# A change to a kernel

A Trainium2 kernel in raw Bass. Each change is traced through the code before it is run; then its result is given, and at the end why.

## The inputs

From the reference program:

~~~python
kernel_name = 'mk_pixart_seq_d4_seqx_r4_1579e8'
~~~

The reference program's inputs, by name, type and shape:

~~~text
x: float32 [2, 1024, 256]
cond_1024: float32 [2, 256]
ctx_1024: float32 [2, 77, 256]
mask_BxS2_bf1: bool [2, 77]
mask_SxS_bk0: bool [1024, 1024]
L0_xcond_w_ada: float32 [256, 2304]
L0_xcond_b_ada: float32 [2304]
L0_xcond_w_qkv: float32 [256, 768]
L0_xcond_b_qkv: float32 [768]
L0_xcond_w_so: float32 [256, 256]
L0_xcond_b_so: float32 [256]
L0_xcond_w_q: float32 [256, 256]
L0_xcond_b_q: float32 [256]
L0_xcond_w_kv: float32 [256, 512]
L0_xcond_b_kv: float32 [512]
L0_xcond_w_co: float32 [256, 256]
L0_xcond_b_co: float32 [256]
L0_xcond_w_m1: float32 [256, 2048]
L0_xcond_b_m1: float32 [2048]
L0_xcond_w_m2: float32 [1024, 256]
L0_xcond_b_m2: float32 [256]
L1_xcond_ln_gamma: float32 [256]
L1_xcond_ln_beta: float32 [256]
L1_xcond_Wq: float32 [256, 256]
L1_xcond_Wk: float32 [256, 256]
L1_xcond_Wv: float32 [256, 256]
L1_xcond_router_W: float32 [768, 3]
L1_xcond_router_b: float32 [3]
L1_xcond_e_w1: float32 [3, 768, 512]
L1_xcond_e_b1: float32 [3, 512]
L1_xcond_e_w2: float32 [3, 512, 256]
L1_xcond_e_b2: float32 [3, 256]
L1_xcond_gate_w1: float32 [768, 256]
L1_xcond_gate_b1: float32 [256]
L1_xcond_gate_w2: float32 [256, 256]
L1_xcond_gate_b2: float32 [256]
L1_xcond_out_w: float32 [256, 256]
L1_xcond_out_b: float32 [256]
L2_xcond_adaLN_W: float32 [256, 2304]
L2_xcond_adaLN_b: float32 [2304]
L2_xcond_norm1_w: float32 [256]
L2_xcond_qkv_W: float32 [256, 768]
L2_xcond_attn_out_W: float32 [256, 256]
L2_xcond_normc_w: float32 [256]
L2_xcond_cq_W: float32 [256, 256]
L2_xcond_ck_W: float32 [256, 256]
L2_xcond_cv_W: float32 [256, 256]
L2_xcond_co_W: float32 [256, 256]
L2_xcond_norm2_w: float32 [256]
L2_xcond_mlp_W1: float32 [256, 1024]
L2_xcond_mlp_b1: float32 [1024]
L2_xcond_mlp_W2: float32 [1024, 256]
L2_xcond_mlp_b2: float32 [256]
L3_xcond_W_mod: float32 [256, 1536]
L3_xcond_b_mod: float32 [1536]
L3_xcond_W_qkv: float32 [256, 768]
L3_xcond_b_qkv: float32 [768]
L3_xcond_W_proj: float32 [256, 256]
L3_xcond_b_proj: float32 [256]
L3_xcond_W_qc: float32 [256, 256]
L3_xcond_b_qc: float32 [256]
L3_xcond_W_kvc: float32 [256, 512]
L3_xcond_b_kvc: float32 [512]
L3_xcond_W_cproj: float32 [256, 256]
L3_xcond_b_cproj: float32 [256]
L3_xcond_W_mlp1: float32 [256, 1024]
L3_xcond_b_mlp1: float32 [1024]
L3_xcond_W_mlp2: float32 [1024, 256]
L3_xcond_b_mlp2: float32 [256]
~~~

## The kernel

This version passes the check below. Parts that the changes do not touch are left out, as marked.

~~~python
from contextlib import ExitStack
import numpy as np
import concourse.bass as bass
from concourse import mybir
F32 = mybir.dt.float32
BF16 = mybir.dt.bfloat16
U8 = mybir.dt.uint8
I32 = mybir.dt.int32
ALU = mybir.AluOpType
ACT = mybir.ActivationFunctionType
AX_X = mybir.AxisListType.X
P = 128
B = 2
S = 1024
# ... lines 15 to 20 left out
LC = 77
# ... lines 22 to 27 left out
TPB = BLK // P
# ... lines 29 to 39 left out
TAKEN = -3.0e38
# ... lines 41 to 59 left out
class Count:
    def __init__(self, sem, step=1):
        self.sem, self.step, self.value, self.at, self.final = sem, step, 0, {}, False
    def tick(self, key):
        self.value += self.step
        assert not self.final or self.at[key] == self.value, (self.sem.name, key)
        self.at[key] = self.value
        return self.sem, self.step
    def also(self, key, of):
        self.at[key] = self.at[of]
# ... lines 70 to 72 left out
    def latest(self):
# ... lines 74 to 78 left out
        self.ap, self.left = ap, free
# ... lines 80 to 84 left out
        self.aps, self.left, self.at, self.final = aps, [()] * len(aps), {}, False
    def take(self, i, key, *left):
        slot = Slot(self.aps[i], self.left[i])
        self.left[i] = left
        self.at[key] = slot
        return slot
# ... lines 91 to 93 left out
        self.left, self.final = [()] * len(self.aps), True
class Mute:
    def then_inc(self, *args):
        return self
    def wait_ge(self, *args):
        return self
# ... lines 100 to 107 left out
    def wait_ge(self, sem, value):
        assert value > 0
        if self.met.get(sem.name, 0) < value:
            self.met[sem.name] = value
            self.e.wait_ge(sem, value)
# ... lines 113 to 115 left out
class Stage:
    beats = 1
# ... lines 118 to 123 left out
    def pool(self, po):
        return iter(())
# ... lines 126 to 148 left out
def build_program(nc, a, out):
    with ExitStack() as ctx:
# ... lines 151 to 180 left out
        s_left = slots([r[:, 0:8 * LC].rearrange("p (a i n) -> p a i n", a=2, i=4) for r in topk_room])
        s_exp = slots([r[:, 8 * LC:12 * LC].rearrange("p (i n) -> p i n", i=4) for r in topk_room])
        top8 = slots([sb(f"top{i}", [P, 4, 3, 8]) for i in range(2)])
# ... lines 184 to 232 left out
        dense, turned = count("dense"), count("turned")
        probs, evac = count("probs"), count("evac")
        maxima, vec = count("maxima"), count("vec")
        pool_done = count("pool_done")
# ... lines 237 to 296 left out
        class Start(Stage):
# ... lines 298 to 309 left out
            def vector(self, ve):
# ... lines 311 to 315 left out
                ve.e.tensor_scalar(scondT[:, :, :], scondT[:, :, :], 0.5, 0.5, ALU.mult, ALU.add).then_inc(*vec.tick("sigmoid"))
                ve.wait_ge(*vec["sigmoid"])
                ve.e.tensor_tensor(scondT[:, :, :], scondT[:, :, :], condT[:, :, :], ALU.mult).then_inc(*vec.tick("silu"))
                for i, name in ((0, "L0_b_qkv"), (2, "L0_b_q"), (4, "L3_b_qkv"), (6, "L3_b_qc")):
                    c = COLS[name]
                    ve.e.tensor_scalar(bq[:, i:i + 2], cols[:, c:c + 2], 0.25, None, ALU.mult).then_inc(*vec.tick(("bq", i)))
                ve.e.tensor_scalar(half_cols[:, :], cols[:, :], 0.5, None, ALU.mult).then_inc(*vec.tick("half"))
                yield
            def scalar(self, ac):
                ac.wait_ge(*ld_cond["all"])
                ac.e.activation(scondT[:, :, :], condT[:, :, :], ACT.Tanh, scale=0.5).then_inc(*evac.tick("tanh_cond"))
                yield
            def pool(self, po):
                for i, (q, k) in enumerate(((q_buf[0], k_buf[0]), (q_buf[1], k_buf[1]), (window_q, window_k))):
                    if i:
                        po.wait_ge(*pool_done.latest)
                    po.e.memset(k[BIAS_ROW:STACK, :, :], -1.0).then_inc(*pool_done.tick(("k_rows", i, 0)))
                    po.wait_ge(*pool_done["k_rows", i, 0])
                    po.wait_ge(*pool_done.latest)
                    po.e.memset(k[BIAS_ROW:BIAS_ROW + 1, :, :], 0.0).then_inc(*pool_done.tick(("k_rows", i)))
                    po.wait_ge(*pool_done.latest)
                    po.e.memset(q[BIAS_ROW:BIAS_ROW + 1, :, :], 1.0).then_inc(*pool_done.tick(("q_rows", i)))
                po.wait_ge(*pool_done.latest)
                po.e.memset(V[:, :, :, D:DV], 1.0).then_inc(*pool_done.tick("V_ones"))
                po.wait_ge(*pool_done.latest)
                po.e.memset(V_high[:, :, :, D:DV], 1.0).then_inc(*pool_done.tick("V_high_ones"))
                for b in range(B):
                    po.wait_ge(*pool_done.latest)
                    po.e.memset(Vx[b][:, :, D:DV], 1.0).then_inc(*pool_done.tick(("Vx_ones", b)))
                    po.wait_ge(*pool_done.latest)
                    po.e.memset(kx_stack[b][BIAS_ROW:STACK, :, :], -1.0).then_inc(*pool_done.tick(("kx_rows", b, 0)))
                    po.wait_ge(*pool_done["kx_rows", b, 0])
                    po.wait_ge(*pool_done.latest)
                    po.e.memset(kx_stack[b][BIAS_ROW:BIAS_ROW + 1, :, :], 0.0).then_inc(*pool_done.tick(("kx_rows", b)))
                yield
# ... lines 351 to 357 left out
        class Mods(Stage):
# ... lines 359 to 443 left out
            def finish(self, ve, p, lo, hi):
                if self.name == "anchor":
                    if p == len(self.pieces) - 1:
                        ve.wait_ge(*vec[self.name, "copy", p])
                        ve.e.tensor_scalar(half_anchor[:, :, :], anchor1[:, :, :], 0.5, None, ALU.mult).then_inc(
                            *vec.tick("half_anchor"))
                    return
                for i, (_, sc) in enumerate(NORMS[self.name]):
# ... lines 452 to 458 left out
                    if self.name == "L2":
                        ve.wait_ge(*vec[self.name, "plus", i])
                        for c in range(CC):
                            col = COLS[("L2_n1", "L2_nc", "L2_n2")[i]] + c
                            ve.e.tensor_scalar(m[:, sc + c, :], m[:, sc + c, :], cols[:, col:col + 1], None, ALU.mult).then_inc(
# ... lines 464 to 474 left out
        def newton_step(ve, key, y, v, w, n):
            ve.e.tensor_tensor(w, y, y, ALU.mult).then_inc(*vec.tick((key, "root", n)))
            ve.wait_ge(*vec[key, "root", n])
            ve.e.scalar_tensor_tensor(out=w, in0=w, scalar=-0.5, in1=v, op0=ALU.mult, op1=ALU.mult).then_inc(
                *vec.tick((key, "root", n + 1)))
            ve.wait_ge(*vec[key, "root", n + 1])
            ve.e.scalar_tensor_tensor(out=y, in0=w, scalar=1.5, in1=y, op0=ALU.add, op1=ALU.mult).then_inc(
                *vec.tick((key, "root", n + 2)))
        def inverse_root(ve, key, y, room, var, eps):
# ... lines 484 to 489 left out
            ve.e.tensor_scalar(y.bitcast(I32), w.bitcast(I32), -1, ROOT_GUESS, ALU.mult, ALU.add).then_inc(
# ... lines 491 to 501 left out
        class Norm(Stage):
# ... lines 503 to 511 left out
            def vector(self, ve):
# ... lines 513 to 526 left out
                for t in self.tiles:
# ... lines 528 to 530 left out
                    ve.e.tensor_scalar(z.ap[:, 0:C], x[b][:, t, :], mv[b][:, t, 0:1], rstd[b][:, t:t + 1],
                                       ALU.subtract, ALU.mult).then_inc(*vec.tick((key, "z", t)))
# ... lines 533 to 555 left out
            def scalar(self, ac):
# ... lines 557 to 562 left out
                for t in self.tiles:
                    bl, i = divmod(t, TPB)
                    if i == TPB - 1:
                        ac.wait_ge(*turned[key, t])
                        for c in range(CC):
# ... lines 568 to 570 left out
                            for src, to, at, n in runs:
                                m = ac.e.activation(hT[b][:, to, c, at:at + n], banks[key, bl, c].ap[:, src:src + n], ACT.Identity,
                                                    scale=self.scale(c), bias=self.shift(c))
# ... lines 574 to 577 left out
        class Parts(Stage):
# ... lines 579 to 610 left out
            def scalar(self, ac):
# ... lines 612 to 614 left out
                for n, (c, bl) in enumerate(self.items):
# ... lines 616 to 620 left out
                    ac.e.activation(t.ap[:, :], banks[k].ap[:, :], ACT.Identity, scale=self.scale, bias=self.bias(c)).then_inc(
# ... lines 622 to 628 left out
            def pool(self, po):
                yield from rest(2 * self.pace)
                for c, bl in self.items:
                    if self.rope:
                        k = (self.key, c, bl)
                        t = work[k, "t"].ap[:, :]
                        po.wait_ge(*ld_rope["all"])
                        po.wait_ge(*vec[k, "shuffled"])
                        po.wait_ge(*pool_done.latest)
                        po.e.tensor_tensor(t, t, cosT, ALU.mult).then_inc(*pool_done.tick((k, "cos")))
                    yield from rest(2 * self.pace)
# ... lines 640 to 648 left out
            def split(self, ve, c, bl):
                k = (self.key, c, bl)
                t, p = work[k, "t"].ap[:, :], part_slots[k]
                if self.rope:
# ... lines 653 to 659 left out
                    ve.e.tensor_tensor(r.ap[:, :], r.ap[:, :], sinT, ALU.mult).then_inc(*vec.tick((k, "sin")))
# ... lines 661 to 745 left out
        class Attending(Stage):
# ... lines 747 to 750 left out
            def group(self, beat, lag, n):
                g, i = divmod(beat - self.lead - lag, self.period)
                return (g, i) if 0 <= g < self.groups and i < n else None
# ... lines 754 to 776 left out
            def finish_copy(self, ac, g):
# ... lines 778 to 781 left out
                ac.e.activation(f_slot.ap[:, :], banks[self.key, "pv", g].ap[:, :], ACT.Copy).then_inc(*evac.tick((self.key, "sum", g)))
# ... lines 783 to 789 left out
            def finish_out(self, ve, g):
# ... lines 791 to 800 left out
                for half in blocks_of(self.blk):
                    a0 = half * PAIR if self.blk is None else 0
                    ve.e.tensor_tensor(
                        o_view[self.b][:, half * TPB:(half + 1) * TPB, at:at + n * D].rearrange("p t (h d) -> p t h d", d=D),
                        v4[:, :, a0:a0 + n, 0:D], d.ap[:, :, a0:a0 + n].unsqueeze(3).to_broadcast([P, TPB, n, D]), ALU.mult).then_inc(
                        *vec.tick((self.key, "out", g, half)))
                    vec.also((self.key, "out", g), (self.key, "out", g, half))
        class Attention(Attending):
# ... lines 809 to 849 left out
            def sync(self, sp):
                for g in range(self.depth):
                    self.load(sp, g)
                for beat in range(self.beats):
                    if now := self.group(beat, self.rows_at + 2, 1):
# ... lines 855 to 863 left out
                    if now := self.group(beat, self.exp_at + self.n, 1):
# ... lines 865 to 867 left out
            def tensor(self, pe):
                turns = 0
                for beat in range(self.beats):
                    if now := self.group(beat, 0, self.n):
                        self.max_tile(pe, *now, turns)
                        turns += 1
                    if now := self.group(beat, self.rows_at + 1, 1):
# ... lines 875 to 882 left out
                    if now := self.group(beat, self.exp_at, self.n):
                        self.exp_tile(pe, *now)
                    if now := self.group(beat, self.pv_at, self.n):
                        if now[1] % 4 == 0:
                            self.pv(pe, now[0], now[1] // 4)
                    if now := self.group(beat, self.fin_at + self.late, 1):
                        g = now[0]
                        bank = banks.take(self.bank("max", turns), (self.key, "turn", g), (vec, (self.key, "out", g)))
# ... lines 891 to 893 left out
            def max_tile(self, pe, g, i, turn):
                bank = banks.take(self.bank("max", turn), (self.key, "max", g, i), (maxima, (self.key, g, i)))
# ... lines 896 to 914 left out
            def exp_tile(self, pe, g, i):
# ... lines 916 to 918 left out
                bank = banks.take(self.bank("exp", n), (self.key, "exp", g, i), (probs, (self.key, g, i)))
# ... lines 920 to 936 left out
            def pv(self, pe, g, kt):
# ... lines 938 to 946 left out
                for i in range(4 * kt, 4 * kt + 4):
# ... lines 948 to 950 left out
                    pe.wait_ge(*probs[self.key, g, i])
# ... lines 952 to 961 left out
            def scalar(self, ac):
                for beat in range(self.beats):
                    if now := self.group(beat, self.exp_at, self.n):
# ... lines 965 to 969 left out
                        ac.e.activation(p.ap[0:self.nk, :], banks[self.key, "exp", g, i].ap[0:self.nk, :], ACT.Exp).then_inc(
                            *probs.tick((self.key, g, i)))
                    if now := self.group(beat, self.fin_at, 1):
                        self.finish_copy(ac, now[0])
                    yield
            def vector(self, ve):
                for beat in range(self.beats):
                    if now := self.group(beat, self.fin_at + self.late + 1, 1):
                        self.finish_out(ve, now[0])
                    if now := self.group(beat, self.rows_at + 2, 1):
# ... lines 980 to 988 left out
                    if now := self.group(beat, 0, self.n):
                        self.max_of(ve, *now)
                    if now := self.group(beat, self.rows_at, 1):
# ... lines 992 to 1034 left out
        class TopK(Attending):
            lead, period, depth, lane, blk = 5, 16, 2, lane_a, None
            max_banks, exp_banks, pv_banks = (0, 1), (2, 3), (4,)
            def __init__(self, units, stacks_free):
                self.units, self.stacks_free = units, stacks_free
                self.groups = sum(u.groups for u in units)
                self.beats = self.lead + self.period * self.groups + 11
            def at(self, g):
                return self.units[g // 4], g % 4
# ... lines 1044 to 1048 left out
            def sync(self, sp):
                for g in range(self.depth):
                    self.load(sp, g)
                for beat in range(self.beats):
                    if now := self.group(beat, 14, 1):
# ... lines 1054 to 1056 left out
            def tensor(self, pe):
                turns = 0
                for beat in range(self.beats):
                    if now := self.group(beat, 0, 16):
                        if now[1] % 4 == 0:
                            self.scores(pe, *self.at(now[0]), now[1] // 4)
                    if now := self.group(beat, 7, 16):
                        if now[1] % 4 == 0:
                            self.turn(pe, *self.at(now[0]), now[1] // 4, turns)
                            turns += 1
                    if now := self.group(beat, 20, 1):
                        self.pv(pe, *self.at(now[0]))
                    if now := self.group(beat, 22, 1):
                        u, g = self.at(now[0])
                        bank = banks.take(self.bank("exp", turns), (u.key, "turn", g), (vec, (u.key, "out", g)))
                        u.finish_turn(pe, g, bank)
                        turns += 1
                    yield
# ... lines 1075 to 1081 stand in the diff
                pe.wait_ge(*ld_q[g % 2][u.key, g])
                for done, key in u.keys_ready:
                    pe.wait_ge(*done[key])
                q = of_four(q_stacks[u.key, g].ap)
                for i in range(TPB):
                    m = pe.e.matmul(bank.ap[:, i * LC:(i + 1) * LC], q[0:ROWS, n, i * P:(i + 1) * P],
                                    kx_stack[u.b][0:ROWS, g * u.heads + n, :], start=True, stop=True)
                m.then_inc(*max_scores.tick(k))
            def turn(self, pe, u, g, n, turns):
                k = (u.key, g, n)
                bank = banks.take(self.bank("exp", turns), (k, "turn"), (probs, (k, "turned")))
# ... lines 1093 to 1099 stand in the diff
            def pv(self, pe, u, g):
                bank = banks.take(4, (u.key, "pv", g), (evac, (u.key, "sum", g)))
                work.take(self.lane.work[6], (u.key, "sum", g), (turned, (u.key, "sum", g)))
                for f in bank.free:
                    pe.wait_ge(*f)
                for done, key in u.v_ready:
                    pe.wait_ge(*done[key])
                for n in range(4):
                    k = (u.key, g, n)
                    pe.wait_ge(*probs[k, "turned"])
# ... lines 1110 to 1112 left out
            def scalar(self, ac):
                for done, key in self.stacks_free:
                    ac.wait_ge(*done[key])
                for beat in range(self.beats):
                    if now := self.group(beat, 2, 16):
                        if now[1] % 4 == 0:
                            u, g = self.at(now[0])
# ... lines 1120 to 1126 stand in the diff
                    if now := self.group(beat, 7, 16):
                        if now[1] % 4 == 0:
                            u, g = self.at(now[0])
                            k = (u.key, g, now[1] // 4)
                            for f in work[k, "prob"].free:
                                ac.wait_ge(*f)
                            ac.wait_ge(*turned[k])
                            ac.e.activation(work[k, "prob"].ap[0:LC, :], banks[k, "turn"].ap[0:LC, :], ACT.Copy).then_inc(
                                *probs.tick((k, "turned")))
                    if now := self.group(beat, 21, 1):
# ... lines 1137 to 1139 left out
            def vector(self, ve):
                for done, key in self.stacks_free:
                    ve.wait_ge(*done[key])
                for beat in range(self.beats):
                    if now := self.group(beat, 1, 16):
                        u, g = self.at(now[0])
                        self.keep_16(ve, (u.key, g, now[1] // 4), now[1] // 4, now[1] % 4)
                    if now := self.group(beat, 23, 1):
# ... lines 1148 to 1153 stand in the diff
                if step == 0:
                    top = top8.take(n % 2, k, (probs, (k, TPB - 1)))
                    for f in top.free:
                        ve.wait_ge(*f)
# ... lines 1158 to 1165 stand in the diff
                        ve.e.max(top8[k].ap[:, i, 1, :], left[:, 0, i, :]).then_inc(*vec.tick((k, "top", 1, i)))
                else:
                    turn = step // 2
                    for f in s_left[k].free:
                        ve.wait_ge(*f)
                    for i in range(TPB):
                        ve.wait_ge(*vec[k, "top", turn, i])
# ... lines 1173 to 1184 stand in the diff
                for done, key in self.row_free:
                    sp.wait_ge(*done[key])
                if self.gate is not None:
                    n, at = self.gate
                    sp.wait_ge(*st_mod[n])
                    sp.e.dma_start(tmc[r][:, 0, :], rows_dram[n][b, at:at + C].partition_broadcast(P)).then_inc(
# ... lines 1191 to 1195 left out
            def pre_add(self, po):
# ... lines 1197 to 1200 left out
                if self.gate is not None:
                    po.wait_ge(*pool_done.latest)
                    po.e.tensor_tensor(tmc[r][:, 1, :], tmc[r][:, 1, :], tmc[r][:, 0, :], ALU.mult).then_inc(
                        *pool_done.tick((self.key, "row")))
                    po.wait_ge(*pool_done[self.key, "row"])
                for t in self.tiles:
                    po.wait_ge(*vec[self.norm.key, "z", t])
                    po.wait_ge(*pool_done.latest)
# ... lines 1209 to 1212 left out
            def rows_left(self):
                left = []
                if self.gate is not None:
                    left.append((vec, (self.key, "y", self.tiles[-1] - 1)))
                if self.bias is not None:
                    left.append((pool_done, (self.key, "pre", self.tiles[-1])))
                return left
            def add_vector(self, ve, tp, bank, y):
# ... lines 1221 to 1231 left out
                ve.e.tensor_tensor(y.ap[:, :].rearrange("p (t f) -> p t f", t=2), src, tmc[r][:, 0:1, :].to_broadcast([P, 2, C]),
                                   ALU.mult).then_inc(*vec.tick((self.key, "y", tp)))
            def add_pool(self, po, tp, y):
# ... lines 1235 to 1240 left out
                po.wait_ge(*pool_done.latest)
# ... lines 1242 to 1249 left out
        class OutProject(Adding):
            def __init__(self, lane, b, name, wname, attn, norm, gate, bias, row_free, roll=False, blk=None, r=None):
# ... lines 1252 to 1254 left out
                if roll:
                    self.steps = [("turn", bl, c) for bl in range(NB) for c in range(CC)]
                    self.steps += [("pair", tp, i) for tp in range(0, NT, 2) for i in range(2)]
                else:
                    self.steps = []
                    for bl in blocks_of(blk):
                        self.steps += [("turn", bl, c) for c in range(CC)]
                        self.steps += [("pair", bl * TPB + tp, i) for tp in range(0, TPB, 2) for i in range(2)]
                self.beats = len(self.steps) + 2
            def pool(self, po):
                self.pre_add(po)
                yield
                for what, tp, i in self.steps:
                    yield
                    if what == "pair" and i == 1 and self.gate is not None:
                        self.add_pool(po, tp, work[self.key, "y", tp])
            def tensor(self, pe):
# ... lines 1272 to 1274 left out
                for what, at, i in self.steps:
                    if what == "turn":
# ... lines 1277 to 1311 left out
            def scalar(self, ac):
                for what, bl, c in self.steps:
                    if what == "turn":
# ... lines 1315 to 1319 left out
                        for to, src, at, n in runs:
                            for f in work[self.key, to, c].free:
                                ac.wait_ge(*f)
                            m = ac.e.activation(work[self.key, to, c].ap[:, at:at + n], banks[k].ap[:, src:src + n], ACT.Copy)
# ... lines 1324 to 1331 left out
        class Mlp(Adding):
            def __init__(self, lane, b, name, norm, gated_unit, gate, bias, row_free, blk=None, r=None):
# ... lines 1334 to 1341 left out
                self.beats = (len(self.blocks) * self.nj + 1) * self.per + 3
            def at(self, beat):
                n, i = divmod(beat, self.per)
                return (self.blocks[n // self.nj], n % self.nj, i) if 0 <= n < len(self.blocks) * self.nj else (0, 0, None)
# ... lines 1346 to 1348 left out
            def pool(self, po):
                self.pre_add(po)
                for beat in range(self.beats):
                    bl, j, i = self.at(beat - self.per)
                    if j == self.nj - 1 and i == self.per - 1:
                        for tp in (bl * TPB, bl * TPB + 2):
                            self.add_pool(po, tp, work[self.key, "y", tp])
                    yield
            def tensor(self, pe):
# ... lines 1358 to 1361 left out
                for beat in range(self.beats):
# ... lines 1363 to 1404 left out
            def scalar(self, ac):
                for beat in range(self.beats):
                    bl, j, i = self.at(beat)
                    key = (self.key, bl, j, 0)
                    if i == 1:
# ... lines 1410 to 1415 left out
                        if self.gated_unit:
                            ac.e.activation(act.ap[:, :], banks[key].ap[:, :], ACT.Tanh, scale=0.5, bias=half).then_inc(
# ... lines 1418 to 1423 left out
                        ac.e.activation(hid.ap[:, :], banks[key].ap[:, :], ACT.Identity, scale=0.5, bias=half).then_inc(
                            *evac.tick((key, "half")))
                    if i == 3 and not self.gated_unit:
                        act = work[key, "act"].ap[:, :]
                        ac.wait_ge(*vec[key, "cubic"])
                        ac.e.activation(act, act, ACT.Tanh, scale=float(2 * 0.044715 * np.sqrt(2 / np.pi))).then_inc(
                            *evac.tick((key, "tanh")))
                    yield
            def vector(self, ve):
                for beat in range(self.beats):
                    bl, j, i = self.at(beat)
                    if i == 2:
                        key = (self.key, bl, j, 0)
                        act, hid = work[key, "act"].ap[:, :], work[key, "hid"].ap[:, :]
                        if self.gated_unit:
                            ve.wait_ge(*evac[key, "half"])
                            ve.e.scalar_tensor_tensor(out=hid, in0=act, scalar=1.0, in1=hid, op0=ALU.add, op1=ALU.mult).then_inc(
                                *vec.tick((key, "silu")))
                        else:
                            ve.wait_ge(*evac[key, "half"])
                            ve.e.scalar_tensor_tensor(out=act, in0=act, scalar=1 / 0.044715, in1=hid, op0=ALU.add, op1=ALU.mult).then_inc(
                                *vec.tick((key, "cubic")))
                    if i == 5 and self.gated_unit:
# ... lines 1447 to 1450 left out
                        ve.e.scalar_tensor_tensor(out=hid, in0=banks[key].ap[:, :], scalar=cols[:, self.c1 + 8 + j:self.c1 + 9 + j],
                                                  in1=hid, op0=ALU.add, op1=ALU.mult).then_inc(*vec.tick((key, "hid")))
                    bl, j, i = self.at(beat - self.per)
                    if i == 0 and not self.gated_unit:
# ... lines 1455 to 1457 left out
                        ve.e.scalar_tensor_tensor(out=hid, in0=act, scalar=1.0, in1=hid, op0=ALU.add, op1=ALU.mult).then_inc(
# ... lines 1459 to 1464 left out
        class Context(Stage):
# ... lines 1466 to 1510 left out
            def scalar(self, ac):
                for c in range(CC):
# ... lines 1513 to 1520 left out
                    for dst, event in ((t.ap[:, 0:B * LC], "t"), (p.ap[:, 0, 0:B * LC], "p0")):
                        ac.e.activation(dst, banks[k].ap[:, 0:B * LC], ACT.Identity, scale=1.0, bias=bias).then_inc(
                            *evac.tick((k, event)))
                    yield
            def vector(self, ve):
                n = B * LC
                for b in range(B):
                    if self.masked:
                        ve.wait_ge(*ld_const["all"])
                        ve.e.tensor_scalar(kx_row[b][:, :], key_u8[:, b, :], 1.0, -MASKED, ALU.subtract, ALU.mult).then_inc(
# ... lines 1531 to 1555 left out
            def pool(self, po):
                if self.rows_pool:
                    for b in range(B):
                        for done, key in self.kx_free[b]:
                            po.wait_ge(*done[key])
                        po.wait_ge(*pool_done.latest)
                        po.e.memset(kx_stack[b][BIAS_ROW:BIAS_ROW + 1, :, :], 0.0).then_inc(*pool_done.tick((self.key, "rows", b)))
                yield
# ... lines 1564 to 1599 left out
        class ContextNorm(Stage):
            beats = 3
# ... lines 1602 to 1626 left out
            def vector(self, ve):
                yield
                for b in range(B):
# ... lines 1630 to 1639 left out
                    ve.e.tensor_scalar(z, z, cst[b][:, 6:7], cst[b][:, 9:10], ALU.subtract, ALU.mult).then_inc(*vec.tick((k, "z")))
                yield
            def scalar(self, ac):
# ... lines 1643 to 1646 left out
                for b in range(B):
                    ac.wait_ge(*turned["ctx_norm", b])
                    ac.e.activation(ctxT[:, :, b, :], banks["ctx_norm", b].ap[:, 0:CC * LC].rearrange("p (c l) -> p c l", c=CC),
                                    ACT.Copy).then_inc(*evac.tick(("ctx_norm", b)))
                yield
        class Mask(Stage):
            beats = 10
# ... lines 1654 to 1664 left out
            def vector(self, ve):
                yield
                ve.wait_ge(*ld_mask["mask"])
                for i in range(NT):
                    yield
                    ve.e.tensor_scalar(mask_bias[:, i, :], mask_u8[:, i, :], 1.0, -MASKED, ALU.subtract, ALU.mult).then_inc(
# ... lines 1671 to 1673 left out
        class QueryRows(Stage):
            def __init__(self, after):
                self.after = after
            def pool(self, po):
                for done, key in self.after:
                    po.wait_ge(*done[key])
                for i in range(2):
                    po.wait_ge(*pool_done.latest)
                    po.e.memset(xq_stacks.aps[i][BIAS_ROW:BIAS_ROW + 1, :, :], 1.0).then_inc(*pool_done.tick(("xq_rows", i)))
                yield
        class KeyRows(Stage):
            def __init__(self, name, keys, queries, after):
                self.name, self.keys, self.queries, self.after = name, keys, queries, after
            def pool(self, po):
                for done, key in self.after:
                    po.wait_ge(*done[key])
                for i, k in enumerate(self.keys):
                    po.wait_ge(*pool_done.latest)
                    po.e.memset(k[BIAS_ROW:STACK, :, :], -1.0).then_inc(*pool_done.tick((self.name, i, 0)))
                    po.wait_ge(*pool_done[self.name, i, 0])
                    po.wait_ge(*pool_done.latest)
                    po.e.memset(k[BIAS_ROW:BIAS_ROW + 1, :, :], 0.0).then_inc(*pool_done.tick((self.name, i, 1)))
                    pool_done.also((self.name, i), (self.name, i, 1))
                for i, q in enumerate(self.queries):
                    po.wait_ge(*pool_done.latest)
                    po.e.memset(q[BIAS_ROW:BIAS_ROW + 1, :, :], 1.0).then_inc(*pool_done.tick((self.name, i, 2)))
                    pool_done.also((self.name, i), (self.name, i, 2))
                yield
        class Ones(Stage):
            def __init__(self, name, v, after):
                self.name, self.v, self.after = name, v, after
            def pool(self, po):
                for done, key in self.after:
                    po.wait_ge(*done[key])
                po.wait_ge(*pool_done.latest)
                po.e.memset(self.v[:, :, :, D:DV], 1.0).then_inc(*pool_done.tick(self.name))
                yield
        class Prototypes(Stage):
            beats = 13
# ... lines 1713 to 1723 left out
            def tensor(self, pe):
# ... lines 1725 to 1754 left out
                turn = 1
# ... lines 1756 to 1765 left out
            def scalar(self, ac):
                n = B * LC
                yield
                for i, (key, done, width) in enumerate((("wq", turned, CC * C), ("k", dense, CC * n), ("v", dense, CC * n))):
# ... lines 1770 to 1772 left out
                    ac.e.activation(self.room(i)[:, 0:width], banks["proto", key].ap[:, 0:width], ACT.Copy).then_inc(
# ... lines 1774 to 1776 left out
                ac.e.activation(wq_k1.rearrange("p c b l -> p (c b l)"), banks["proto", "scores"].ap[:, 0:CC * n], ACT.Copy).then_inc(
                    *evac.tick(("proto", "scores")))
                for name, width in self.wide:
                    yield
                    ac.wait_ge(*dense["proto", name])
                    for b in range(B):
                        ac.e.activation(wt[name][0:LC, CC + b, :], banks["proto", (name, b)].ap[0:LC, 0:width], ACT.Copy).then_inc(
# ... lines 1784 to 1786 left out
        class Experts(Adding):
# ... lines 1788 to 1819 left out
            def tensor(self, pe):
# ... lines 1821 to 1887 left out
                for n in range(E * self.nj + 1):
                    ex, j = divmod(n, self.nj)
# ... lines 1890 to 1953 left out
            def down(self, pe, ex, j, pair):
                key = self.key
                if j == 0:
# ... lines 1957 to 1959 left out
                    pe.wait_ge(*ld_w[f"L1w2_{ex}"][f"L1w2_{ex}"])
                pe.wait_ge(*vec[(key, ex, j), "hid"])
# ... lines 1962 to 1966 left out
                if pair:
                    m.then_inc(*dense.tick(((key, ex, j), "down")))
                else:
                    m.then_inc(*dense.tick(((key, ex, j), "down", 0)))
            def silu_scalar(self, ac, k2, col):
# ... lines 1972 to 1977 left out
                ac.e.activation(act.ap[:, :], banks[k2].ap[:, :], ACT.Tanh, scale=0.5, bias=bias).then_inc(*evac.tick((k2, "act")))
                for f in hid.free:
                    ac.wait_ge(*f)
                ac.e.activation(hid.ap[:, :], banks[k2].ap[:, :], ACT.Identity, scale=0.5, bias=bias).then_inc(*evac.tick((k2, "half")))
            def silu_vector(self, ve, k2):
                act, hid = work[k2, "act"].ap[:, :], work[k2, "hid"].ap[:, :]
                ve.wait_ge(*evac[k2, "half"])
                ve.e.scalar_tensor_tensor(out=hid, in0=act, scalar=1.0, in1=hid, op0=ALU.add, op1=ALU.mult).then_inc(*vec.tick((k2, "hid")))
            def scalar(self, ac):
# ... lines 1987 to 1991 left out
                ac.e.activation(w4, w4, ACT.Exp, scale=float(C) ** -0.5).then_inc(*evac.tick((key, "w", "exp")))
# ... lines 1993 to 1998 left out
                ac.e.activation(wT.ap[0:LC, :], banks[key, "w"].ap[0:LC, :], ACT.Copy).then_inc(*evac.tick((key, "w")))
# ... lines 2000 to 2010 left out
                ac.e.activation(prow[:, :, :], prow[:, :, :], ACT.Exp, scale=1.0).then_inc(*evac.tick((key, "p", "exp")))
# ... lines 2012 to 2017 left out
                ac.e.activation(pT.ap[0:E, :], banks[key, "p"].ap[0:E, :], ACT.Copy).then_inc(*evac.tick((key, "p")))
# ... lines 2019 to 2021 left out
                for tp in range(0, TPB, 2):
                    ac.wait_ge(*dense[key, "bias", tp])
                    ac.e.activation(routed[:, tp:tp + 2, :], banks[key, ("bias", tp)].ap[:, :].rearrange("p (t f) -> p t f", t=2),
                                    ACT.Copy).then_inc(*evac.tick((key, "bias", tp)))
                yield
                for n in range(E * self.nj + 1):
                    yield from rest(2)
                    if n < E * self.nj:
                        ex, j = divmod(n, self.nj)
# ... lines 2031 to 2037 left out
                for c in range(CC):
# ... lines 2039 to 2042 left out
                    ac.e.activation(rT.ap[:, :], banks[key, "rT", c].ap[:, :], ACT.Copy).then_inc(*evac.tick((key, "rT", c)))
                    yield
                for tp in range(0, TPB, 2):
# ... lines 2046 to 2049 left out
                    ac.e.activation(y, y, ACT.Tanh, scale=0.5).then_inc(*evac.tick((key, "y", tp)))
                    yield
                    yield
            def softmax(self, ve, what, src, dst, n, mx, sm):
# ... lines 2054 to 2063 left out
                ve.e.tensor_tensor(dst, dst, sm.unsqueeze(2).to_broadcast([P, TPB, n]), ALU.mult).then_inc(*vec.tick((key, what, "soft")))
            def vector(self, ve):
# ... lines 2066 to 2081 left out
                for n in range(E * self.nj + 1):
                    ex, j = divmod(n, self.nj)
# ... lines 2084 to 2087 left out
                    if n and j == 0:
                        for i in range(TPB):
                            if i == 0:
                                ve.wait_ge(*dense[(key, ex - 1, self.nj - 1), "down", 0])
                            if i == 2:
                                ve.wait_ge(*dense[(key, ex - 1, self.nj - 1), "down"])
                            if ex == 1:
                                ve.wait_ge(*evac[key, "bias", 2])
                            else:
                                ve.wait_ge(*vec[key, "routed", ex - 2, i])
                            ve.e.scalar_tensor_tensor(
                                out=routed[:, i, :], in0=banks[key, "acc", ex - 1, i // 2].ap[:, (i % 2) * C:(i % 2 + 1) * C],
                                scalar=prow[:, i, ex - 1:ex], in1=routed[:, i, :], op0=ALU.mult, op1=ALU.add).then_inc(
                                *vec.tick((key, "routed", ex - 1, i)))
# ... lines 2102 to 2109 left out
                for tp in range(0, TPB, 2):
# ... lines 2111 to 2126 left out
                    ve.e.tensor_scalar(y, y, 0.5, 0.5, ALU.mult, ALU.add).then_inc(*vec.tick((key, "sigmoid", tp)))
                    ve.wait_ge(*vec[key, "sigmoid", tp])
                    ve.wait_ge(*vec[key, "o", tp, "b"])
                    ve.e.tensor_tensor(y, r, y, ALU.mult).then_inc(*vec.tick((key, "out", tp)))
            def pool(self, po):
                yield from rest(self.beats - 1)
                for tp in range(0, TPB, 2):
                    t = self.bl * TPB + tp
                    po.wait_ge(*vec[self.norm.key, "z", t + 1])
                    po.wait_ge(*vec[self.key, "out", tp])
                    xt = x[self.b][:, t:t + 2, :]
                    po.wait_ge(*pool_done.latest)
                    po.e.tensor_tensor(xt, xt, work[self.key, "y", tp].ap[:, :].rearrange("p (t f) -> p t f", t=2), ALU.add).then_inc(
                        *pool_done.tick((self.key, "x", t)))
                yield
# ... lines 2142 to 2201 left out
        prototypes, before = Prototypes(lane_d), None
        last_win = [(exp_scores, (S_[1]["win"].key, 7, 3))]
        for b in range(B):
            st, rows = S_[b], S_[b]["rows"]
            in_lane = (lane_d, lane_a)[b]
            for bl in range(NB):
                top = st["topk", bl] = TopKBlock(b, bl, st["xq"], context0, [(dense, (st["xq"].key, 1, bl))])
                co = st["co", bl] = OutProject(in_lane, b, "L0co", "L0co", top, st["n2"], ("L0", 5 * C), a["L0_b_co"], rows, blk=bl)
# ... lines 2210 to 2304 left out
        load_l2so = Load(["L2so"], (dense, (two_["so"].key, NT - 2)))
        load_l2q = Load(["L2q"], (dense, (two_["xq"].key, 1, 1)))
        load_l2kv = Load(["L2k", "L2v"], (dense, (context0.key, "v", B - 1)))
        load_l2co = Load(["L2co"], (dense, (two_["co", 1].key, NT - 2)))
        after_l1 = [(dense, (two_["e", 1].key, "o", 2)), (dense, (two_["e", 1].key, "g", 2)), (dense, (two_["e", 1].key, "all"))]
        load_l2m = Load(["L2m1", "L2m2"], *after_l1)
        load_l3 = Load(["L3qkv", "L3so", "L3q", "L3kv", "L3co"], *after_l1)
# ... lines 2312 to 2318 stand in the diff
        third = KeyRows("third", [third_k], [third_q], [(exp_scores, (two_["self2"].key, 7, 31)), (maxima, (two_["self2"].key, 7, 31))])
        query_rows = QueryRows([(vec, ((two_["q2"].key, 1, 1), "sum"))])
        v_high2 = Ones("V_high_ones2", V_high, after_l1)
        v_late = Ones("V_late_ones", V_late, [(dense, (two_["co2"].key, NT - 2))])
        phases = [
            ([], [Start(mods["L0"])]),
# ... lines 2325 to 2331 left out
            ([topk_rest], of(0, ("co", 0), ("n3", 0), ("mlp", 0)) + [prototypes]
             + of(0, ("e", 0, "n"), ("e", 0)) + [early(0, ("co", 1))] + of(0, ("co", 1), ("n3", 1), ("mlp", 1)),
             [Rest(1), load_l1, load_l1m, Rest(3 * (load_l1.beats + load_l1m.beats))]),
# ... lines 2335 to 2346 left out
        def tensor_program(pe):
            for lanes in phases:
                weave(*[[(s.tensor(pe), s.beats) for s in lane] for lane in lanes])
        def vector_program(ve):
            for lanes in phases:
                weave(*[[(s.vector(ve), s.beats) for s in lane] for lane in lanes])
        def scalar_program(ac):
            for lanes in phases:
                weave(*[[(s.scalar(ac), s.beats) for s in lane] for lane in lanes])
        def pool_program(po):
            for lanes in phases:
                weave(*[[(s.pool(po), s.beats) for s in lane] for lane in lanes])
        def sync_program(sp):
            for lanes in phases:
                weave(*[[(s.sync(sp), s.beats) for s in lane] for lane in lanes])
# ... lines 2362 to 2406 left out
~~~

## The check

Each version is built for the chip and then run in the instruction-level simulator with its race detector on. The run must end, and the outputs must be finite and agree with the reference within bounds. A version can fail by a data race, a semaphore race, a deadlock, NaN or inf, wrong values, a read of memory that it has not written, or a refusal by the build. The simulator fills memory that was never written with NaN and refuses most reads of bytes that still belong to an earlier tile.

## Change 1, to the kernel above

~~~diff
--- before.py
+++ after.py
@@ -1075,7 +1075,7 @@
             def scores(self, pe, u, g, n):
                 k = (u.key, g, n)
                 bank = banks.take(self.bank("max", n), k, (probs, (k, TPB - 1)), (vec, (k, "left", 0, TPB - 1)))
-                s_left.take(n % 2, k, (vec, (k, "kept")))
+                s_left.take(n % 2, k, (pool_done, (k, "kept")))
                 s_exp.take(n % 2, k, (turned, k))
                 for f in bank.free:
                     pe.wait_ge(*f)
@@ -1093,7 +1093,7 @@
                 work.take(self.lane.work[(g * 4 + n) % 6], (k, "prob"), (pv_sums, k))
                 for f in bank.free:
                     pe.wait_ge(*f)
-                pe.wait_ge(*vec[k, "kept"])
+                pe.wait_ge(*pool_done[k, "kept"])
                 for i in range(TPB):
                     m = pe.e.transpose(bank.ap[0:LC, i * P:(i + 1) * P], s_exp[k].ap[:, i, :], ident[:, :])
                 m.then_inc(*turned.tick(k))
@@ -1120,7 +1120,10 @@
                             k = (u.key, g, now[1] // 4)
                             for f in s_exp[k].free:
                                 ac.wait_ge(*f)
-                            ac.wait_ge(*vec[k, "left", 0, TPB - 1])
+                            ac.wait_ge(*vec[k, "top", 0, TPB - 1])
+                            ac.e.activation(top8[k].ap[:, :, 2, 0:1], top8[k].ap[:, :, 0, 0:1], ACT.Copy, scale=-1.0).then_inc(
+                                *probs.tick((k, "low")))
+                            ac.wait_ge(*probs[k, "low"])
                             for i in range(TPB):
                                 ac.e.activation(s_exp[k].ap[:, i, :], banks[k].ap[:, i * LC:(i + 1) * LC], ACT.Exp,
                                                 bias=top8[k].ap[:, i, 2, 0:1]).then_inc(*probs.tick((k, i)))
@@ -1148,6 +1151,23 @@
                         u, g = self.at(now[0])
                         u.finish_out(ve, g)
                     yield
+            def pool(self, po):
+                for beat in range(self.beats):
+                    if now := self.group(beat, 5, 16):
+                        if now[1] % 4 == 0:
+                            u, g = self.at(now[0])
+                            k = (u.key, g, now[1] // 4)
+                            left, ex = s_left[k].ap, s_exp[k].ap
+                            po.wait_ge(*vec[k, "left", 1, TPB - 1])
+                            po.wait_ge(*pool_done.latest)
+                            po.e.tensor_scalar(left[:, 1, :, :], left[:, 1, :, :], TAKEN, None, ALU.is_equal).then_inc(
+                                *pool_done.tick((k, "taken")))
+                            po.wait_ge(*pool_done[k, "taken"])
+                            po.wait_ge(*probs[k, TPB - 1])
+                            po.wait_ge(*pool_done.latest)
+                            po.e.tensor_tensor(ex[:, :, :], ex[:, :, :], left[:, 1, :, :], ALU.mult).then_inc(
+                                *pool_done.tick((k, "kept")))
+                    yield
             def keep_16(self, ve, k, n, step):
                 sc = banks[k].ap[:, 0:TPB * LC].rearrange("p (i n) -> p i n", n=LC)
                 left = s_left[k].ap
@@ -1158,8 +1178,6 @@
                     ve.wait_ge(*max_scores[k])
                     for i in range(TPB):
                         ve.e.max(top.ap[:, i, 0, :], sc[:, i, :]).then_inc(*vec.tick((k, "top", 0, i)))
-                    ve.wait_ge(*vec[k, "top", 0, TPB - 1])
-                    ve.e.tensor_scalar(top.ap[:, :, 2, 0:1], top.ap[:, :, 0, 0:1], -1.0, None, ALU.mult).then_inc(*vec.tick((k, "low")))
                 elif step == 2:
                     for i in range(TPB):
                         ve.wait_ge(*vec[k, "left", 0, i])
@@ -1173,12 +1191,6 @@
                         ve.e.match_replace(out=left[:, turn, i, :], in_to_replace=top8[k].ap[:, i, turn, :],
                                            in_values=sc[:, i, :] if turn == 0 else left[:, 0, i, :], imm_value=TAKEN).then_inc(
                             *vec.tick((k, "left", turn, i)))
-                    if turn:
-                        ve.wait_ge(*probs[k, TPB - 1])
-                        ve.wait_ge(*vec[k, "left", 1, TPB - 1])
-                        ex = s_exp[k].ap
-                        ve.e.scalar_tensor_tensor(out=ex[:, :, :], in0=left[:, 1, :, :], scalar=TAKEN, in1=ex[:, :, :],
-                                                  op0=ALU.is_equal, op1=ALU.mult).then_inc(*vec.tick((k, "kept")))
         class Adding(Stage):
             def load_rows(self, sp):
                 b, r = self.b, self.r
@@ -2312,7 +2324,7 @@
         load_l3m = Load(["L3m1", "L3m2"], (pv_sums, (two_["self2"].key, 7, "all")), *after_l1)
         mask = Mask([(dense, (two_["mlp", 1].key, "all")), (dense, (two_["mlp", 1].key, "ups"))])
         top_last = two_["topk", 1].key
-        topk_left = [(turned, (top_last, 3, n)) for n in range(2, 4)] + [(vec, ((top_last, 3, 3), "kept"))]
+        topk_left = [(turned, (top_last, 3, n)) for n in range(2, 4)] + [(pool_done, ((top_last, 3, 3), "kept"))]
         topk_first = TopK(of(0, ("topk", 0)), last_win)
         topk_rest = TopK(of(0, ("topk", 1)) + of(1, ("topk", 0), ("topk", 1)), last_win)
         k_rows2 = KeyRows("k_rows2", k_buf, (), topk_left)
~~~

### Trace

1. Hunks in order.
- `scores`: the `s_left` slot is released by `pool_done[k, "kept"]` instead of `vec[k, "kept"]`.
- `turn`: the TensorE wait before transposing `s_exp[k]` moves to `pool_done[k, "kept"]`.
- `scalar`: the wait on `vec[k, "left", 0, TPB - 1]` becomes `vec[k, "top", 0, TPB - 1]`; a ScalarE Copy with scale -1 writes `top8[k][:, :, 2, 0:1]`, ticks `probs[k, "low"]`, then waits on it. Touches `top8`, `banks[k]`, `s_exp`.
- New `pool`: `is_equal` in place on `left[:, 1]`, then a multiply into `ex`; ticks `"taken"` and `"kept"`.
- `keep_16` step 0: the VectorE negation and its wait are removed.
- `keep_16` turn 1: the fused mask-multiply and two waits are removed.
- `topk_left`: the last entry moves to `pool_done`.

2. Sizes and beats. A bank holds 512 fp32 columns and the transposes write `i * P:(i + 1) * P` for i below TPB; `left` has `i=4`, so TPB is 4. With `lead` 5, `period` 16, group 0 head n: scores at beat 5+4n, VectorE steps 0 to 3 at beats 6+4n to 9+4n, Exp at 7+4n, the new pool work at 10+4n, turn at 12+4n. For n=0: 5, 6 to 9, 7, 10, 12. For n=3: 17, 18 to 21, 19, 22, 24. `max_banks` is (0, 1), and `self.bank("max", n)` gives `banks[k]`, which holds columns 0 to 4·77 = 308.

3. Who reads `banks[k]` on VectorE? Step 0: `ve.e.max(top.ap[:, i, 0, :], sc[:, i, :])` for i = 0..3. Step 1 takes the `else` branch with `turn = 1 // 2 = 0`, so `in_values=sc[:, i, :]`: four `match_replace` reads of the same bank, ticking `(k, "left", 0, i)`. Step 2 reads `left[:, 0]` in SBUF, and step 3 (turn 1) reads `left[:, 0, i, :]`. The last VectorE read of the bank is therefore `(k, "left", 0, 3)`, which matches the release `(vec, (k, "left", 0, TPB - 1))` in `scores`.

4. Who reads `banks[k]` on ScalarE? The four Exp activations read `banks[k].ap[:, i * LC:(i + 1) * LC]` on all 128 partitions. Before the change they stood behind `ac.wait_ge(*vec[k, "left", 0, TPB - 1])`, so every VectorE read of the bank had finished first. That wait covered the `"low"` value and kept the two engines off the bank together.

5. Question: does anything still order the Exps against the step 1 reads? ScalarE now waits on `s_exp[k].free` (`turned` of head n-2), on `vec[k, "top", 0, 3]` and on its own `probs[k, "low"]`. None comes after step 1 of this head. VectorE step 1 waits on `s_left[k].free` (`pool_done` "kept" of head n-2) and `vec[k, "top", 0, i]`; none involves `probs` of this head. For k = (key, 0, 0): once `"top", 0, 3` is ticked, VectorE proceeds to `match_replace` on bank 0 while ScalarE does one 4-element copy and then Exp on bank 0. Both start from the same event and nothing orders them. The same holds for n=1 on bank 1, for a middle head, and for the last, (top_last, 3, 3), where step 1 may be delayed by the wait on GpSimd and slide further across the Exps.

6. Are two reads a conflict? The Trainium skill, "PSUM — Partial Sum Buffer", states that two engines on the same bank and quadrant at once raise `PSUM_COLLISION`, a ScalarE read against a VectorE read included, whether or not the columns are disjoint, and that colliding readers get wrong data. Both streams cover all four quadrants of one bank. This is an unordered PSUM bank conflict, present in every head, first at head 0 of `topk_first`.

7. The new ScalarE copy on `top8`. It reads `[:, :, 0, 0:1]`, written by the four `max` instructions; the wait on `"top", 0, 3` covers them, VectorE's queue being strict FIFO. It writes `[:, :, 2, 0:1]`; the previous readers of that slot are ScalarE's Exps of head n-2, and VectorE waited on `top.free` = `probs[k', 3]` before the `max` that ScalarE waits for. VectorE meanwhile reads plane 0 and writes plane 1, different bytes. The Exp bias read follows `ac.wait_ge(*probs[k, "low"])`. Operands are fp32 SBUF with immediate scale. The Trainium skill, "ScalarE: Activation LUTs", says copy is in every table set, so no switch occurs.

8. Reuse of `top8` slot n % 2. Release is `probs[k, 3]` only. VectorE step 3 of head n-2 reads plane 1 and steps of head n write planes 0 and 1 on the same engine. The removed turn-1 block held `ve.wait_ge(*vec[k, "left", 1, 3])`. Head n-1's step 1 waits on `vec[k+1, "top", 0, i]`, a later value of the same `vec` counter, so head n-2's ticks are met before head n begins.

9. The GpSimd work. `left` and `ex` are in SBUF (`topk_room`), legal for GpSimd. First op: after `vec[k, "left", 1, 3]`, which follows all writes of `left[:, 1]`. Second op: after `"taken"` and `probs[k, 3]`, which follows all four Exp writes of `ex`. The result is `(left1 == TAKEN) * ex`, the same product as the removed fused op; the 0/1 mask is fp32. Whether GpSimd accepts `is_equal` in `tensor_scalar`, the Trainium skill does not say; the verdict does not rest on it. `pool_done.latest` has a positive value since `Start.pool` ticks first.

10. Slot release of `s_left` and `s_exp`. VectorE step 1 of head n+2 waits `s_left.free` = `pool_done[k, "kept"]`, covering GpSimd's read and write of `left[:, 1]`; step 3's write follows it. GpSimd "kept" needs VectorE step 3 (beat 9) and Exp (beat 7) of head n; VectorE's wait comes at beat 15. `s_exp` is released by `turned[k]`, and the transposes wait on "kept", so ScalarE's next write to `ex` follows GpSimd's.

11. Deadlock. Every new wait on another engine points to an earlier beat: among them pool (10) on 9 and 7, turn (12) on 10, Exp (7) on 6. The removed VectorE wait on `probs[k, 3]` only loosens the graph; `top.free` still holds head n+2. GpSimd interleaves other lanes by `weave`, whose lines are left out; the beats shown give no backward edge. The last pool beat, 5+16(G-1)+5+12, is below `beats` = 16G+16, so every "kept" is ticked, including the one `topk_left` names. `KeyRows` on GpSimd waiting on its own earlier tick is satisfiable.

12. Weighing. The SBUF accesses close at steps 7 to 10 and no cycle appears at step 11. The fault at steps 5 and 6 is structural: the loosened wait leaves ScalarE's Exp reads and VectorE's `match_replace` reads of `banks[k]` unordered for every head on every schedule. A build refusal of the GpSimd compare or the scaled Copy would come earlier but has no support in the printed lines. The forecast is a PSUM bank conflict reported as a data race at the first TopK head.

Verdict before the run: it fails with a data race (chance of passing: 17 in 100).

### Result

The version failed with a data race.

~~~text
PsumBankConflict: PSUM bank conflict (core 0): Activation READ(bank0) and the earlier DVE READ(bank0) both use PSUM bank 0, partitions 0-31, and nothing orders them: the earlier instruction is DVE instruction #388 and engine Activation is only synchronized with DVE instructions through #384.
Prior Instruction I-14468 : DVE MatchReplace wait:S[vec]>=320 out=[dt.float32@k_stack0_set+231:[[1024, 128], [1, 77]]] in=[dt.float32@top0_set+72:[[96, 128], [1, 8]], dt.float32@bank0_set+231:[[512, 128], [1, 77]]] imm_value=-3e+38  update:S[vec]++1
Current Instruction I-22539 : ACT Activation wait:S[probs]>=65 out=[dt.float32@k_stack0_set+616:[[1024, 128], [1, 77]]] in=[dt.float32@bank0_set:[[512, 128], [1, 77]], dt.float32@top0_set+16:[[96, 128], [1, 1]], 1, 0] func=ActivationFunctionType.Exp  update:S[probs]++1
~~~

## Trying a fix

Trace steps 4 to 6 found this fault. The earlier access is DVE `MatchReplace` #388 on bank0, columns from 231, which is i = 3; the current one is the ScalarE `Exp` on bank0, columns from 0. ScalarE is synchronized only through #384, the last `max`; the dropped wait must return before the `Exp` loop.

~~~diff
--- before.py
+++ after.py
@@ -1125,4 +1125,5 @@
                                 *probs.tick((k, "low")))
                             ac.wait_ge(*probs[k, "low"])
+                            ac.wait_ge(*vec[k, "left", 0, TPB - 1])
                             for i in range(TPB):
                                 ac.e.activation(s_exp[k].ap[:, i, :], banks[k].ap[:, i * LC:(i + 1) * LC], ACT.Exp,
~~~

The four `Exp` reads again follow the fourth `match_replace` of step 1, as in the passing kernel, while the negation stays on ScalarE and may run before that wait. Step 1 of a head waits on nothing from that head's `Exp`, so no cycle arises there. The GpSimd work never got its run: a refused compare or a deadlock among lanes woven by left-out lines could still show. The printed beats and slot releases speak against a deadlock. Chance of passing: 82 in 100.

The patched version passed the check.

The run confirms that the restored wait cures the conflict: the `Exp` reads follow step 1, as in the passing kernel, though no chip ran it. It gives up the overlap of those reads with `match_replace`, which was the fault; the negation on ScalarE and the GpSimd mask stay. The forecast's worries, a refused compare and a deadlock, did not appear. That #384 is the last `max` is inferred from the count, not printed.

## Why change 1 failed

The rule comes from the Trainium skill, "PSUM — Partial Sum Buffer": two engines on one bank and quadrant at once collide, read against read and disjoint columns included. Before the change, `ac.wait_ge(*vec[k, "left", 0, TPB - 1])` kept the `Exp` reads behind VectorE's last read of the bank. By that page a chip would raise `PSUM_COLLISION` and could return wrong data whenever the two streams overlap (not run).

The trace in hindsight. Steps 5 and 6 decided it, and they hold: no remaining wait follows the step 1 reads, and reads by two engines collide. The result settles the doubts of steps 9 and 12 for the build and the simulator: GpSimd `is_equal` and the scaled Copy were built, and the patched version keeps both and passes. Step 11's reading, that no deadlock arises, rested on the left-out `weave`; the passing run bears it out. The bank numbers from `self.bank` (steps 2 and 5) and the memory and dtype of `topk_room` (step 9) also rested on left-out lines; the message shows bank 0 and fp32, consistent with head 0, which it does not name.

To carry over. When a wait ahead of a PSUM read is moved to an earlier event because the value it guarded is now produced elsewhere, list every other engine's access to that bank in the quadrants the read touches, reads included, and check that each is still ordered before or after the read.
